# Gated graph mixing, skip LSTM and two routed expert layers

A Trainium2 kernel in raw Bass, and a series of changes to it. Each change is traced through the code, then its result is given.

The kernel keeps 64 token tiles in `X` and handles them in eight groups of eight. In the first phase PE mixes nodes with the adjacency matrix and runs the router's hidden layer, ACT copies PSUM banks and applies Gelu and Tanh, DVE finishes the residual and stores router logits, and Pool finishes most of the layer-norm statistics. Tokens are then scattered by expert into DRAM, SP streams them through the first expert layer, and Pool gathers the rows back before the graph layers, the LSTM steps and a second routed layer. Every engine has its own queue with explicit semaphores, and most waits are on a running count such as `rb.lg` at `b + 1`. PSUM banks and several SBUF regions are reused, so a count often marks both that data is ready and that a buffer is free.

## The inputs

The reference program's inputs, by name, type and shape:

~~~text
x: float32 [32, 256, 128]
adj: float32 [256, 256]
L0_gnn_bias_in: float32 [256, 128]
L0_gnn_bias_out: float32 [256, 128]
L0_gnn_gate_w_in: float32 [128, 1]
L0_gnn_gate_b_in: float32 [256, 1]
L0_gnn_gate_w_out: float32 [128, 1]
L0_gnn_gate_b_out: float32 [256, 1]
L0_gnn_loop_gate: float32 [128, 1]
L0_ffn_W1: float32 [128, 512]
L0_ffn_b1: float32 [512]
L0_ffn_Wg: float32 [512, 8]
L0_ffn_bg: float32 [8]
L0_ffn_Wd: float32 [8, 512, 128]
L0_ffn_bd: float32 [8, 128]
L1_gnn_Wg0: float32 [128, 128]
L1_gnn_bg0: float32 [128]
L1_gnn_Wg1: float32 [128, 128]
L1_gnn_bg1: float32 [128]
L1_gnn_Wih: float32 [4, 512, 128]
L1_gnn_Whh: float32 [4, 512, 128]
L1_gnn_bih: float32 [4, 512]
L1_gnn_bhh: float32 [4, 512]
L1_ffn_router_w: float32 [8, 128]
L1_ffn_w1: float32 [8, 341, 128]
L1_ffn_w2: float32 [8, 128, 341]
L1_ffn_w3: float32 [8, 341, 128]
~~~

## The kernel

This version passes the check below. Parts that the changes do not touch are left out, as marked.

~~~python
from contextlib import ExitStack, contextmanager
import concourse.bass as bass
from concourse import mybir
P = 128
F32 = mybir.dt.float32
I32 = mybir.dt.int32
U32 = mybir.dt.uint32
ALU = mybir.AluOpType
ACT = mybir.ActivationFunctionType
AX_X = mybir.AxisListType.X
PE_ENGINE = mybir.EngineType.PE
DVE_ENGINE = mybir.EngineType.DVE
SP_ENGINE = mybir.EngineType.SP
LN_EPS = 1e-5
RSQRT_MAGIC = 0x5F3759DF
TOPK_EPS = 1e-9
BANK = 512
QUAD = 32
def bcast(ap, axis, n):
    v = ap.unsqueeze(axis)
    shape = list(v.shape)
    shape[axis] = n
    return v.broadcast_to(shape)
class HiddenSems:
    def __init__(self, tr, xt, h, act, lg):
        self.tr, self.xt, self.h, self.act, self.lg = tr, xt, h, act, lg
class RouteSems(HiddenSems):
    def __init__(self, xn, tr, xt, h, act, lg, st, flat, ranks, ranks_sb, mask, tiles):
        super().__init__(tr, xt, h, act, lg)
        self.xn, self.st = xn, st
        self.flat, self.ranks, self.ranks_sb, self.mask, self.tiles = flat, ranks, ranks_sb, mask, tiles
@contextmanager
def pairs(eng, first, end):
    with eng.Fori(0, (end - first) // 2) as h:
        yield 2 * h + first
def build(nc, x, adj_t, bias_io, gate_w, gate_b, w1, b1, wg, bg, wd, bd, g0_w, g0_b, g1_w, g1_b, wih_t, whh_t, bih, bhh,
          router_t, up_t, down_t, out):
    TOK, D = x.shape
    NTILE = TOK // P
    N = adj_t.shape[0]
    MC = N // P
    E = router_t.shape[1]
    HID = w1.shape[1]
    KH = HID // P
    UP = up_t.shape[2] // 2
    KU = -(-UP // P)
    HC = UP // KU
    MAX_SKIP = wih_t.shape[0]
    GATES = 4
    assert D == P and E == 8 and MC == 2 and MAX_SKIP == 4 and HC * KU == UP
    HALVES = 2
    NH = NTILE // HALVES
    NSLOT0 = -(-(NH + E - 1) // 4) * 4
    NSLOT1 = -(-(2 * NH + E - 1) // 8) * 8
    with ExitStack() as ctx:
        def sb(name, shape, dt=F32):
            return ctx.enter_context(nc.sbuf_tensor("sb_" + name, shape, dt))
        def sem(name):
            return ctx.enter_context(nc.semaphore(name))
        DR = D + 4
        sorted_in = [nc.dram_tensor(f"sorted_in{h}", [NSLOT0 * P, D], F32, kind="Internal").ap() for h in range(HALVES)]
        sorted_out = [nc.dram_tensor(f"sorted_out{h}", [NSLOT0 * P, D], F32, kind="Internal").ap() for h in range(HALVES)]
        expert_in = [nc.dram_tensor(f"expert_in{h}", [NSLOT1 * P, DR], F32, kind="Internal").ap() for h in range(HALVES)]
        PADS = HALVES * NSLOT1 * P
        expert_out = nc.dram_tensor("expert_out", [PADS + 2 * TOK, D], F32, kind="Internal").ap()
        X = sb("X", [P, NTILE, D])
# ... lines 67 to 69 left out
        XN = R1[:, :].rearrange("p (t d) -> p t d", d=D)
        XR = R1[:, 0:NH * DR].rearrange("p (t d) -> p t d", d=DR)
        xn = [sb(f"xn{u}", [P, 8, D]) for u in range(2)]
        XS = sb("XS", [P, 2 * 8 * DR])
# ... lines 74 to 92 left out
        BIG = sb("BIG", [P, 4 * 2 * UP + E * KU * D])
# ... lines 94 to 107 left out
        ST = sb("ST", [P, NTILE, 6])
        MEAN = sb("MEAN", [P, NTILE])
        RSTD = sb("RSTD", [P, NTILE])
# ... lines 111 to 114 left out
        LG = sb("LG", [P, NTILE, E])
        NMR = sb("NMR", [P, NTILE])
        GT = sb("GT", [P, NTILE])
# ... lines 118 to 122 left out
        bank = [ctx.enter_context(nc.psum_tensor(f"bank{i}", [P, BANK], F32)) for i in range(8)]
# ... lines 124 to 133 left out
        NX = 8
# ... lines 135 to 158 left out
        WA_ALL, WB_ALL, W_ALL = 16 * len(loads_a), 16 * len(loads_b), 16 * len(loads_w)
        NA = NTILE // 8
# ... lines 161 to 165 left out
        LN_BATCHES = ((0, 1), (1, 4), (4, 8))
        GATE_BATCHES = ((0, 1), (1, 4), (4, 6), (6, 8))
        def gate_bank(g):
            return 6 if batch_of(g, GATE_BATCHES) == 1 else 7
        def batch_of(g, batches):
            return [g < end for first, end in batches].index(True)
# ... lines 172 to 176 left out
        ZW = 8 * D
# ... lines 178 to 183 left out
        def link(eng, ins):
            ins.then_inc(dve_step, 1)
            n_dve[0] += 1
            eng.wait_ge(dve_step, n_dve[0])
        def route_sems(tag):
            return RouteSems(*(sem(f"{tag}_{n}") for n in (
                "normed", "transposed", "copied", "hidden", "gelu", "logits", "staged",
                "softmax", "ranks", "ranks_copied", "mask", "tiles")))
        rb, rd = route_sems("b1"), route_sems("d1")
        b1_part, b1_part_sb = sem("b1_partial"), sem("b1_partial_sb")
        NG = NTILE // 4
        Ht = [view(R2, u * KH * BANK, KH, BANK) for u in range(2)]
        EH = E * NH
        part_sb = [view(R2, 2 * KH * BANK + 8 * EH + u * BANK, BANK) for u in range(2)]
        class RouteSpace:
            def __init__(self, region, at):
                self.oh = [view(region, at + k * EH, E, NH) for k in range(2)]
                self.mask, self.tot, self.cum, self.rank, self.w1, self.w2 = (
                    view(region, at + k * EH, E, NH) for k in range(2, 8))
                self.tcmp = view(region, at, NSLOT1, E)
# ... lines 204 to 209 left out
        def by_token(v):
            return v.rearrange("p e t -> p (e t)").rearrange("p (t e) -> p t e", e=E)
        def flat(v):
            return v.rearrange("p e t -> p (e t)")
# ... lines 214 to 226 left out
        F = R2
        WK = NH * P
# ... lines 229 to 245 left out
        RING = 8
# ... lines 247 to 254 left out
        NF = NH // 8
# ... lines 256 to 259 left out
        GH = NH // MC
        Fn = F[:, 0:N * GH].rearrange("p (n b) -> p n b", b=GH)
        Fb = F[:, 0:N * GH].rearrange("p (n b) -> p b n", b=GH)
        lstm_steps = []
        for p, parts in ((1, 8), (2, 4), (3, 4), (4, 2)):
            nw = N // p
            edges = [nw * i // parts for i in range(parts + 1)]
            for i in range(0, parts, 2):
                for t in range(p):
                    for s in range(2):
                        lstm_steps.append((p, t, s, edges[i + s], edges[i + s + 1] - edges[i + s]))
        NL = len(lstm_steps)
        assert all(cw * GH <= BANK for p, t, s, w0, cw in lstm_steps)
        def nodes_of(p, t, w0, cw):
            first = w0 * p + t
            return Fn[:, first:first + (cw - 1) * p + 1:p, :]
        def gates_of(t):
            return (0, 2, 1, 3) if t > 0 else (0, 2, 3)
        gates_before, sums_before = [0], [0]
        for step in lstm_steps:
            gates_before.append(gates_before[-1] + len(gates_of(step[1])))
            sums_before.append(sums_before[-1] + (step[1] > 0))
        def inputs_done(n):
            p, t, s, w0, cw = lstm_steps[n]
            done = [m + 1 for m in range(n) if lstm_steps[m][0] == p - 1 and lstm_steps[m][1] == p - 2
                    and lstm_steps[m][3] * (p - 1) < (w0 + cw) * p
                    and w0 * p < (lstm_steps[m][3] + lstm_steps[m][4]) * (p - 1)]
            return max(done) if done else 0
        def sweep(eng, first, end, body, ahead=2, more=False, behind=1):
            for g in range(first, first + ahead):
# ... lines 290 to 309 left out
        def wait_from(eng, semaphore, value):
            if not (isinstance(value, int) and value == 0):
                eng.wait_ge(semaphore, value)
# ... lines 313 to 319 left out
        def known_below(g, n):
            return isinstance(g, int) and g < n
        NGH = NG // HALVES
        NXH = NX // HALVES
# ... lines 324 to 327 left out
        def _(sp):
# ... lines 329 to 345 left out
            def rows_of(rows, g, n):
                return rows[bass.ds(g * (n * P), n * P), :].rearrange("(t p) d -> p t d", p=P)
            def b2_store(g, k, u):
                half = b2_half[1]
                sp.wait_ge(b2_yo, g + 1)
                sp.dma_start(rows_of(sorted_out[half], g - half * B2H, 4), yb[u]).then_inc(b2_out[u], 16)
            def b2_load(g, u):
                half = b2_half[0]
                if not known_below(g, 2):
                    sp.wait_ge(b2_tr, g - 1)
                sp.dma_start(xs[u][:, 0:4, :], rows_of(sorted_in[half], g - half * B2H, 4)).then_inc(b2_in[u], 16)
            b2_half = [0, 0]
            def b2_both(g, k, u):
                b2_load(g, u)
                b2_store(g - 2, k - 1, u)
            sp.wait_ge(s_scat[0][0], 16 * NH)
            b2_load(0, 0)
            b2_load(1, 1)
            for half in range(HALVES):
                first = half * B2H
                if half > 0:
                    sp.wait_ge(s_scat[0][half], 16 * NH)
                    b2_half[0] = half
                    for g in range(first, first + 2):
                        b2_both(g, g // 2, g % 2)
                b2_half[1] = half
                run_pairs(sp, first + 2, first + B2H, b2_both)
            for g in range(NB2 - 2, NB2):
                b2_store(g, g // 2, g % 2)
# ... lines 375 to 386 left out
            def d2_weights(g):
# ... lines 388 to 391 left out
                for j in range(8):
                    if g > 0:
                        sp.wait_ge(d2_h, 8 * g - 7 + j)
                    elif j == 4:
                        sp.wait_ge(l_g, HALVES * gates_before[NL])
                    sp.dma_start(wst[j], up_t[bass.ds(er[j], 1), :, :].rearrange("a p n -> p (a n)")).then_inc(d2_up_in[j], 16)
            def d3_load(half):
# ... lines 399 to 432 left out
        def _(pool):
            def step(ins):
                ins.then_inc(pool_step, 1)
                n_pool[0] += 1
                pool.wait_ge(pool_step, n_pool[0])
# ... lines 438 to 454 left out
            pool.iota(iota_s[:, :], [[1, NSLOT1]], base=0, channel_multiplier=0,
                      allow_small_or_imprecise_dtypes=True).then_inc(const_ready, 1)
            def ln_finish(lo, hi, negated, done):
                me, ve, mo, vo = (ST[:, lo:hi, i] for i in (1, 2, 4, 5))
                s, d, v, t = (ln_p[:, i, 0:hi - lo] for i in range(4))
                guess = ln_pi[:, 0:hi - lo]
                pool.tensor_tensor(s, me, mo, ALU.add)
                pool.tensor_tensor(d, me, mo, ALU.subtract)
                step(pool.tensor_tensor(v, ve, vo, ALU.add))
                pool.tensor_scalar(MEAN[:, lo:hi], s, 0.5, None, ALU.mult)
                pool.tensor_scalar(v, v, 1.0 / D, LN_EPS, ALU.mult, ALU.add)
                step(pool.tensor_scalar(d, d, 0.5, None, ALU.mult))
                step(pool.tensor_tensor(d, d, d, ALU.mult))
                step(pool.tensor_tensor(v, v, d, ALU.add))
                step(pool.tensor_scalar(guess, v.bitcast(I32), -0.5, float(RSQRT_MAGIC), ALU.mult, ALU.add))
                y = guess.bitcast(F32)
                for i in range(3):
                    step(pool.tensor_tensor(t, y, y, ALU.mult))
                    step(pool.tensor_tensor(t, t, v, ALU.mult))
                    step(pool.tensor_scalar(t, t, -0.5, 1.5, ALU.mult, ALU.add))
                    ins = pool.tensor_tensor(RSTD[:, lo:hi], y, t, ALU.mult)
                    if i < 2 or negated:
                        step(ins)
                    y = RSTD[:, lo:hi]
                if negated:
                    step(pool.tensor_tensor(t, MEAN[:, lo:hi], RSTD[:, lo:hi], ALU.mult))
                    ins = pool.tensor_scalar(NMR[:, lo:hi], t, -1.0, None, ALU.mult)
                ins.then_inc(done, 1)
            for first, end in LN_BATCHES:
                pool.wait_ge(a_st, end)
                ln_finish(8 * first, 8 * end, True, a_ln)
            for g in range(1, NA):
                pool.wait_ge(a_st2, g + 1)
                ln_finish(8 * g, 8 * g + 8, False, a_rstd)
            def scatter(layer, half, r, K):
                pool.wait_ge(r.tiles, half + 1)
                if half == 0:
                    pool.wait_ge(zeroed, ZEROS)
                rows, src = (sorted_in, XN[:, half * NH:(half + 1) * NH, :]) if layer == 0 else (expert_in, XR)
                for t in range(half * NH, (half + 1) * NH):
                    for k in range(K):
                        pool.indirect_dma_start(
                            out=rows[half], out_offset=bass.IndirectOffsetOnAxis(ap=dest_i[:, k, t:t + 1], axis=0),
                            in_=src[:, t - half * NH, :], in_offset=None).then_inc(s_scat[layer][half], 16)
            def gather(half):
                done = (half + 1) * B2H
                pool.wait_ge(b2_out[0], 16 * (done - done // 2))
                pool.wait_ge(b2_out[1], 16 * (done // 2))
                pool.wait_ge(s_scat[0][half], 16 * NH)
                for t in range(half * NH, (half + 1) * NH):
                    pool.indirect_dma_start(
                        out=XN[:, t, :], out_offset=None, in_=sorted_out[half],
                        in_offset=bass.IndirectOffsetOnAxis(ap=dest_i[:, 0, t:t + 1], axis=0)).then_inc(s_gath[t // 8], 16)
            def rows_home(i):
                pool.wait_ge(d2_yo, i + 1)
                pool.indirect_dma_start(
                    out=expert_out, out_offset=bass.IndirectOffsetOnAxis(ap=slot_row[:, i:i + 1], axis=0),
                    in_=yd[i // 8 % RING][:, i % 8, :], in_offset=None).then_inc(d2_out[i // 8 % RING], 16)
            for half in range(HALVES):
                scatter(0, half, rb, 1)
            for half in range(HALVES):
                gather(half)
            for half in range(HALVES):
# ... lines 518 to 521 left out
        def _(act):
            def copy_xt(r, g, u):
                act.wait_ge(r.tr, g + 1)
                act.activation(xt[u][:, 0:BANK], bank[u][:, :], ACT.Copy).then_inc(r.xt, 1)
            act.wait_ge(wa_in, WA_ALL)
            def z_norm(g):
                act.wait_ge(a_ln, batch_of(g, LN_BATCHES) + 1)
                for t in range(8 * g + 4, 8 * g + 8):
                    ins = act.activation(XN[:, t, :], X[:, t, :], ACT.Identity, scale=RSTD[:, t:t + 1], bias=NMR[:, t:t + 1])
                ins.then_inc(z_xn2, 1)
            def z_copy(g):
                if g >= 2:
                    act.wait_ge(z_z, g - 1)
                for h in range(2):
                    act.wait_ge(z_tr, 2 * g + h + 1)
                    act.activation(zt[g % 2][:, h * BANK:(h + 1) * BANK], bank[h][:, :], ACT.Copy).then_inc(z_xt, 1)
            def z_tanh(i):
                first, end = GATE_BATCHES[i]
                act.wait_ge(z_zb, i + 1)
                act.activation(th[:, 8 * first:8 * end, :], zb[:, 8 * first:8 * end, :], ACT.Tanh, scale=0.5).then_inc(z_th, 1)
            def a_gated(g, first, end):
                if first == 0:
                    act.wait_ge(z_s, batch_of(g, GATE_BATCHES) + 1)
                    if g > 0:
                        act.wait_ge(a_t1, g)
                for j in range(first, end):
                    t = 8 * g + j % 8
                    if j < 8:
                        ins = act.activation(q2[:, j, :], bias_sb[:, j % MC, 1, :], ACT.Copy, scale=sg[:, t, 1:2])
                    else:
                        ins = act.activation(q3[:, j - 8, :], XN[:, t, :], ACT.Copy, scale=sg[:, t, 2:3])
                    if j == 7:
                        ins.then_inc(a_c2, 1)
                    elif j == 15:
                        ins.then_inc(a_c3, 1)
# ... lines 557 to 569 left out
            def b1_copy(b):
                act.wait_ge(rb.tr, b + 1)
                act.activation(xt[b // 2 % 2][:, b % 2 * BANK:(b % 2 + 1) * BANK], bank[b % 2][:, :], ACT.Copy).then_inc(rb.xt, 1)
            def b1_gelu(b, c):
                act.wait_ge(rb.h, KH * b + c + 1)
                if c == 0 and b >= 2:
                    act.wait_ge(b1_part, b - 1)
                act.activation(Ht[b % 2][:, c, :], bank[2 + c % 2][:, :], ACT.Gelu, bias=b1_sb[:, c:c + 1]).then_inc(rb.act, 1)
            def b1_part_copy(b):
                act.wait_ge(b1_part, b + 1)
                if b >= 2:
                    act.wait_ge(rb.lg, b - 1)
                act.activation(part_sb[b % 2], bank[6][:, :], ACT.Copy).then_inc(b1_part_sb, 1)
            def route_copies(layer, r, half):
                w = space[layer, half]
                act.wait_ge(r.ranks, half + 1)
                act.activation(flat(w.rank), bank[1][:, 0:EH], ACT.Copy)
                act.activation(flat(w.tot), bank[1][:, EH:2 * EH], ACT.Copy).then_inc(r.ranks_sb, 1)
            def route_exp(layer, r, half):
                w = space[layer, half]
                act.wait_ge(r.flat, 2 * half + 1)
                act.activation(w.w1, w.w2, ACT.Exp).then_inc(r.flat, 1)
            b1_copy(0)
            b1_copy(1)
            z_norm(4)
            z_norm(5)
            for p in range(NA):
                g = p + 2
                for c in range(KH):
                    b1_gelu(2 * p, c)
                    if p < 2 and c == 1:
                        z_copy(4 + 2 * p)
                    if g < NA:
                        a_gated(g, *((0, 4), (4, 8), (8, 11), (11, 14))[c])
                    if c == 2 and p > 0:
                        b1_part_copy(2 * p - 1)
                for c in range(KH):
                    b1_gelu(2 * p + 1, c)
                    if c == 0 and g < NA:
                        a_gated(g, 14, 16)
                    if p < 2 and c == 0:
                        z_copy(5 + 2 * p)
                    if c == 1:
                        b1_part_copy(2 * p)
                        if p < 2:
                            z_tanh(2 + p)
                        if p == 0:
                            z_norm(6)
                            z_norm(7)
                    if c == 2 and p == NA // HALVES:
                        route_copies(0, rb, 0)
                    if c >= 2 and p + 1 < NA:
                        b1_copy(2 * p + c)
                if p == NA // HALVES:
                    route_exp(0, rb, 0)
            b1_part_copy(NG - 1)
            copy_xt(r2, 0, 0)
            def hidden_body(r, routed):
                def body(g, k, u, first, last):
                    for c in range(KH):
                        act.wait_ge(r.h, KH * g + c + 1)
                        if c == 0 and not known_below(g, 2):
                            act.wait_ge(r.lg, g - 1)
# ... lines 633 to 640 left out
            for half in range(HALVES):
# ... lines 642 to 655 left out
                for n, (p, t, s, w0, cw) in enumerate(lstm_steps):
                    c = cw * GH
                    steps0, gates0 = half * NL, half * gates_before[NL]
                    if n >= 2:
                        act.wait_ge(l_h, steps0 + n - 1)
                    for i, k in enumerate(gates_of(t)):
                        act.wait_ge(l_g, gates0 + gates_before[n] + i + 1)
# ... lines 663 to 665 left out
                    act.activation(tcs[s][:, 0:c], cst[s][:, 0:c], ACT.Tanh).then_inc(l_tc, 1)
                act.wait_ge(l_h, (half + 1) * NL)
                def turn(g0, h0):
                    for u in range(2):
# ... lines 670 to 672 left out
                turns(act, half, turn)
                act.wait_ge(t_x, (half + 1) * NGH)
                def turn(g0, h0):
                    for u in range(2):
# ... lines 677 to 702 left out
        def _(pe):
# ... lines 704 to 714 left out
            def z_transposes(g):
                for h in range(2):
                    pe.wait_ge((z_xn, z_xn2)[h], g + 1)
                    if g > 0:
                        pe.wait_ge(z_xt, 2 * g - 1 + h)
                    if g >= 4:
                        pe.wait_ge(rb.xt, 2 * ((g - 4) // 2) + h + 1)
                    for j in range(4):
                        tr = pe.transpose(bank[h][:, j * P:(j + 1) * P], XN[:, 8 * g + 4 * h + j, :], ident[:, :])
                    tr.then_inc(z_tr, 1)
# ... lines 725 to 730 left out
            def a_mix(g, nch):
                xv = XN[:, 8 * g:8 * g + 8, :].rearrange("p (b c) d -> p b c d", c=MC)
                pe.wait_ge(z_xn, g + 1)
                pe.wait_ge(z_xn2, g + 1)
                if g > 0:
                    pe.wait_ge(a_mul, g)
                for m in range(MC):
                    mm = pe.matmul(bank[4 + nch][:, :].rearrange("p (b d) -> p b d", d=D),
                                   adj_sb[:, m, nch * P:(nch + 1) * P], xv[:, :, m, :],
                                   start=(m == 0), stop=(m == MC - 1))
                mm.then_inc(a_mixed, 1)
            z_transposes(0)
            for nch in range(MC):
# ... lines 744 to 760 left out
            def hidden(r, g, u):
                pe.wait_ge(r.xt, g + 1)
                for c in range(KH):
                    if not known_below(g, 1):
                        pe.wait_ge(r.act, KH * (g - 1) + c + 1)
                    pe.matmul(bank[2 + c][:, :], w1_sb[:, c * P:(c + 1) * P], xt[u][:, 0:BANK],
                              start=True, stop=True).then_inc(r.h, 1)
            def rank(layer, r, half):
                m = flat(space[layer, half].mask)
                pe.wait_ge(r.mask, half + 1)
                pe.matmul(bank[1][:, 0:EH], before[:, :], m, start=True, stop=True)
                pe.matmul(bank[1][:, EH:2 * EH], ones[:, :], m, start=True, stop=True).then_inc(r.ranks, 1)
            def b1_transposes(b):
                pe.wait_ge(rb.xn, b // 2 + 1)
                pe.wait_ge(z_xt, min(8 + 4 * (b // 2), 2 * NA) - 1 + b % 2)
                if b >= 2:
                    pe.wait_ge(rb.xt, b - 1)
# ... lines 778 to 780 left out
            def b1_up(b, c):
                n = KH * b + c
                if c == 0:
                    pe.wait_ge(rb.xt, b + 1)
                if n >= 2:
                    pe.wait_ge(rb.act, n - 1)
                pe.matmul(bank[2 + c % 2][:, :], w1_sb[:, c * P:(c + 1) * P], xt[b // 2 % 2][:, b % 2 * BANK:(b % 2 + 1) * BANK],
                          start=True, stop=True).then_inc(rb.h, 1)
            def b1_partial(b):
                if b > 0:
                    pe.wait_ge(b1_part_sb, b)
                else:
                    pe.wait_ge(z_zb, 2)
                for c in range(KH):
                    pe.wait_ge(rb.act, KH * b + c + 1)
                    mm = pe.matmul(bank[6][c * QUAD:(c + 1) * QUAD, :], wg_sb[:, c, :], Ht[b % 2][:, c, :],
                                   start=True, stop=True, tile_position=(0, c * QUAD))
                mm.then_inc(b1_part, 1)
            def b1_logits(b):
                pe.wait_ge(b1_part_sb, b + 1)
                if b > 0:
                    pe.wait_ge(rb.st, b)
                if b in (0, 2):
                    pe.wait_ge(z_zb, 3 + b // 2)
                for j in range(4):
                    mm = pe.matmul(bank[7][:, j * E:(j + 1) * E], part_sb[b % 2][:, j * P:(j + 1) * P], pick[:, :],
                                   start=True, stop=True)
                mm.then_inc(rb.lg, 1)
            pe.wait_ge(wb_in, WB_ALL)
            pe.wait_ge(bga_ready, 1)
            for b in range(2):
                b1_transposes(b)
            for p in range(NA):
                b = 2 * p
                b1_up(b, 0)
                if p + 2 < NA:
                    a_mix(p + 2, 0)
                b1_up(b, 1)
                if p + 2 < NA:
                    a_mix(p + 2, 1)
                if p < 2:
                    z_transposes(4 + b)
                b1_up(b, 2)
                if p > 0:
                    b1_partial(b - 1)
                b1_up(b, 3)
                if p > 0:
                    b1_logits(b - 1)
                if p == 1:
                    pe.wait_ge(rb.st, b)
                if p < 2:
                    z_products(4 + b)
                    z_transposes(5 + b)
                b1_up(b + 1, 0)
                b1_up(b + 1, 1)
                b1_partial(b)
                if p < 2:
                    z_products(5 + b)
                b1_up(b + 1, 2)
                if p == NA // HALVES:
                    rank(0, rb, 0)
                if p + 1 < NA:
                    b1_transposes(b + 2)
                b1_up(b + 1, 3)
                if p == NA // HALVES:
                    pe.wait_ge(rb.ranks_sb, 1)
                if p + 1 < NA:
# ... lines 848 to 850 left out
            b1_logits(NG - 1)
            pe.wait_ge(rb.xt, NG)
            pe.wait_ge(a_mul, NA)
            pe.wait_ge(rb.st, NG)
            pe.wait_ge(w_in, W_ALL)
            transposes4(0, 0, r2, xs, (b2_in[0], 16))
            def b2_pe(g, k, u, first, last):
# ... lines 858 to 867 left out
                for c in range(KH):
                    pe.wait_ge(b2_act, KH * g + c + 1)
                    for j in range(4):
                        mm = pe.matmul(bank[6 + u][:, j * P:(j + 1) * P], Ht[u][:, c, j * P:(j + 1) * P],
# ... lines 872 to 875 left out
            for half in range(HALVES):
                if half == 0:
                    pe.wait_ge(b2_yo, NB2)
                def turn(g0, h0):
# ... lines 880 to 886 left out
                    for u in range(2):
                        pe.wait_ge(c1_axc, g0 + u + 1)
                        pe.matmul(bank[4 * u + 1][:, :], g0_sb[:, :], axt[u], start=True, stop=True).then_inc(c1_h, 1)
                    for u in range(2):
                        pe.wait_ge(c1_hr, g0 + u + 1)
# ... lines 892 to 903 left out
                turns(pe, half, turn)
                pe.wait_ge(c1_f, (half + 1) * NGH)
                pe.wait_ge(c1_zc, (half + 1) * NGH)
                for n, (p, t, s, w0, cw) in enumerate(lstm_steps):
                    c = cw * GH
# ... lines 909 to 912 left out
                    if t == 0 and inputs_done(n) > 0:
                        pe.wait_ge(l_h, steps0 + inputs_done(n))
                    for k in gates_of(t):
                        mm = pe.matmul(bank[4 * s + k][:, 0:c].rearrange("p (w b) -> p w b", b=GH),
# ... lines 917 to 919 left out
                    if t > 0:
                        pe.wait_ge(l_h, steps0 + n - 1)
                        for k in gates_of(t):
                            pe.matmul(bank[4 * s + k][:, 0:c], whh_sb[:, p - 1, k * P:(k + 1) * P],
# ... lines 924 to 931 left out
                turns(pe, half, turn)
                pe.wait_ge(t_x, (half + 1) * NGH)
                def turn(g0, h0):
                    for u in range(2):
# ... lines 936 to 999 left out
        def _(dve):
            def L(ins):
                link(dve, ins)
            def ln_finish(lo, hi):
                me, ve, mo, vo = (ST[:, lo:hi, i] for i in (1, 2, 4, 5))
                s, d, v, t = (ln_t[:, i, 0:hi - lo] for i in range(4))
                dve.tensor_tensor(s, me, mo, ALU.add)
                dve.tensor_tensor(d, me, mo, ALU.subtract)
                L(dve.tensor_tensor(v, ve, vo, ALU.add))
                dve.tensor_scalar(MEAN[:, lo:hi], s, 0.5, None, ALU.mult)
                dve.tensor_scalar(v, v, 1.0 / D, LN_EPS, ALU.mult, ALU.add)
                L(dve.tensor_tensor(d, d, d, ALU.mult))
                L(dve.scalar_tensor_tensor(v, d, 0.25, v, ALU.mult, ALU.add))
                guess = ln_i[:, 0:hi - lo]
                L(dve.tensor_scalar(guess, v.bitcast(I32), -0.5, float(RSQRT_MAGIC), ALU.mult, ALU.add))
                y = guess.bitcast(F32)
                for i in range(3):
                    L(dve.tensor_tensor(t, y, y, ALU.mult))
                    L(dve.scalar_tensor_tensor(t, t, -0.5, v, ALU.mult, ALU.mult))
                    L(dve.scalar_tensor_tensor(RSTD[:, lo:hi], t, 1.5, y, ALU.add, ALU.mult))
                    y = RSTD[:, lo:hi]
# ... lines 1021 to 1025 left out
            def z_stats(g):
                dve.wait_ge(x_in[g], 16)
                for t in range(8 * g, 8 * g + 8):
                    ins = dve.bn_stats(ST[:, t, :], X[:, t, :])
                ins.then_inc(a_st, 1)
            def norm_tiles(first, end, done):
                for t in range(first, end):
                    ins = dve.tensor_scalar(XN[:, t, :], X[:, t, :], MEAN[:, t:t + 1], RSTD[:, t:t + 1], ALU.subtract, ALU.mult)
                ins.then_inc(done, 1)
            def z_norm(g):
                dve.wait_ge(a_ln, batch_of(g, LN_BATCHES) + 1)
                norm_tiles(8 * g, 8 * g + 4, z_xn)
            def z_gate(i):
                first, end = GATE_BATCHES[i]
                lo, hi, n = 8 * first, 8 * end, 8 * (end - first)
                dve.wait_ge(z_z, end)
                dve.tensor_tensor(zb[:, lo:hi, :].rearrange("p (b c) k -> p b c k", c=MC),
                                  bank[gate_bank(first)][:, 3 * lo:3 * hi].rearrange("p (b c k) -> p b c k", c=MC, k=3),
                                  bcast(gb_sb[:, :, :], 1, n // MC), ALU.add).then_inc(z_zb, 1)
                dve.wait_ge(z_th, i + 1)
                dve.tensor_scalar(sg[:, lo:hi, :], th[:, lo:hi, :], 0.5, 0.5, ALU.mult, ALU.add).then_inc(z_s, 1)
                dve.wait_ge(z_s, i + 1)
                dve.tensor_tensor(us[:, lo:hi], sg[:, lo:hi, 0], sg[:, lo:hi, 1], ALU.add).then_inc(z_us, 1)
            def a_scaled(g):
                dve.wait_ge(a_mixed, MC * g + MC)
                dve.wait_ge(z_us, batch_of(g, GATE_BATCHES) + 1)
                dve.wait_ge(a_c2, g + 1)
                for j in range(8):
                    ins = dve.scalar_tensor_tensor(t1[:, j, :], bias_sb[:, j % MC, 0, :], sg[:, 8 * g + j, 0:1], q2[:, j, :],
                                                   ALU.mult, ALU.add)
                ins.then_inc(a_qs, 1)
                dve.wait_ge(a_qs, g + 1)
                for j in range(8):
                    ins = dve.scalar_tensor_tensor(t1[:, j, :], bank[4 + j % MC][:, j // MC * D:(j // MC + 1) * D],
                                                   us[:, 8 * g + j:8 * g + j + 1], t1[:, j, :], ALU.mult, ALU.add)
                ins.then_inc(a_mul, 1)
            def a_finish(g):
                dve.wait_ge(a_mul, g + 1)
                dve.wait_ge(a_c3, g + 1)
                dve.tensor_tensor(t1, t1, q3, ALU.add).then_inc(a_t1, 1)
                dve.wait_ge(a_t1, g + 1)
                xv = X[:, 8 * g:8 * g + 8, :]
                dve.scalar_tensor_tensor(xv, t1, 0.0, xv, ALU.max, ALU.add).then_inc(a_x, 1)
                dve.wait_ge(a_x, g + 1)
                for t in range(8 * g, 8 * g + 8):
                    ins = dve.bn_stats(ST[:, t, :], X[:, t, :])
                ins.then_inc(a_st2, 1)
            def b1_norm(g):
                if g == 0:
                    dve.wait_ge(a_st2, 1)
                    ln_finish(0, 8)
                else:
                    dve.wait_ge(a_rstd, g)
                norm_tiles(8 * g, 8 * g + 8, rb.xn)
            def b1_store(b):
                dve.wait_ge(rb.lg, b + 1)
                dve.tensor_tensor(LG[:, 4 * b:4 * b + 4, :], bank[7][:, 0:4 * E].rearrange("p (j e) -> p j e", e=E),
                                  bcast(bg_sb[:, :], 1, 4), ALU.add).then_inc(rb.st, 1)
            dve.wait_ge(const_ready, 1)
            z_stats(0)
            z_stats(1)
            z_stats(2)
            z_norm(0)
            for g in range(3, 6):
                z_stats(g)
            dve.wait_ge(wa_in, WA_ALL)
            z_gate(0)
            z_stats(6)
            z_stats(7)
            for g in range(1, 4):
                z_norm(g)
            a_scaled(0)
            a_finish(0)
            dve.wait_ge(wb_in, WB_ALL)
            dve.wait_ge(row_sums, 1)
            dve.tensor_scalar(bga_sb[:, :], bank[3][:, 0:N], g0b_sb[:, 0:1], None, ALU.mult).then_inc(bga_ready, 1)
            b1_norm(0)
            z_norm(4)
            z_norm(5)
            z_gate(1)
            a_scaled(1)
            a_finish(1)
            half_now = [0]
            def norm_rows(r, g, u, ns):
                normalise(g, 4, xn[u][:, 0:4, :], r.xn, ns, 2 * g)
                dve.wait_ge(r.xn, g + 1)
                dve.tensor_copy(XR[:, bass.ds(4 * (g - half_now[0] * NGH), 4), 0:D], xn[u][:, 0:4, :]).then_inc(ns, 1)
            def route(r, half, ns):
                g0 = half * NGH
                for g in range(g0, g0 + 2):
                    norm_rows(r, g, g % 2, ns)
                def body(g, k, u, first, last):
                    if not last:
# ... lines 1119 to 1122 left out
                    dve.tensor_copy(LG[:, bass.ds(4 * g, 4), :],
                                    bank[6 + u][:, 0:4 * E].rearrange("p (j e) -> p j e", e=E)).then_inc(r.st, 1)
                sweep(dve, g0, g0 + NGH - 2, body, 2, more=True)
                for g in range(g0 + NGH - 2, g0 + NGH):
                    body(g, g // 2, g % 2, False, True)
            class Places:
                def __init__(self, layer, half, r, K, nslot):
                    self.w, self.half, self.r, self.K, self.nslot = space[layer, half], half, r, K, nslot
                    self.lo, self.hi = half * NH, (half + 1) * NH
                def begin(self):
                    w, r, half = self.w, self.r, self.half
                    lg = LG[:, self.lo:self.hi, :]
                    top, key, e_of_t = wts[:, 0, :], wts[:, 1, :], "p e t -> p t e"
                    dve.wait_ge(r.st, (half + 1) * NGH)
                    L(dve.tensor_reduce(top, lg, AX_X, ALU.max))
                    dve.tensor_tensor(by_token(w.w2), lg, bcast(top, 2, E), ALU.subtract).then_inc(r.flat, 1)
                    lg_e = lg.rearrange("p t e -> p e t")
                    for k in range(self.K):
                        if k == 1:
                            L(dve.scalar_tensor_tensor(w.cum, w.oh[0], -3e38, lg_e, ALU.mult, ALU.add))
                            lg_e = w.cum
                            L(dve.tensor_reduce(top, w.cum.rearrange(e_of_t), AX_X, ALU.max))
                        L(dve.tensor_tensor(w.oh[k], lg_e, bcast(top, 1, E), ALU.is_equal))
                        L(dve.tensor_tensor(w.oh[k], w.oh[k], bcast(rank_e[:, :], 2, NH), ALU.mult))
                        L(dve.tensor_reduce(key, w.oh[k].rearrange(e_of_t), AX_X, ALU.max))
                        if k == 0 and self.K == 2:
                            dve.tensor_scalar(wts[:, 2, :], key, -1.0, float(E), ALU.mult, ALU.add)
                        L(dve.tensor_tensor(w.oh[k], bcast(rank_e[:, :], 2, NH), bcast(key, 1, E), ALU.is_equal))
                    if self.K == 2:
                        ins = dve.tensor_tensor(w.mask, w.oh[0], w.oh[1], ALU.add)
                    else:
                        ins = dve.tensor_copy(w.mask, w.oh[0])
                    ins.then_inc(r.mask, 1)
# ... lines 1156 to 1197 left out
                def finish(self):
# ... lines 1199 to 1206 left out
                    dve.wait_ge(self.r.tiles, half + 1)
                def part(self, i):
                    if i == 0:
                        self.weights()
                    elif i == 1:
                        self.counts()
                    elif i == 2:
                        self.places()
                    elif i == 3:
                        self.finish()
            in_b = [Places(0, half, rb, 1, NSLOT0) for half in range(HALVES)]
            assert NH <= NL - 3 and HALVES == 2
            in_d = [Places(1, half, rd, 2, NSLOT1) for half in range(HALVES)]
            for p in range(NA):
                if p > 0:
                    b1_store(2 * p - 1)
                if p == NA // HALVES:
                    in_b[0].begin()
                if p + 2 < NA:
                    a_scaled(p + 2)
                if p + 1 < NA:
                    b1_norm(p + 1)
                if p < 2:
                    z_gate(2 + p)
                if p == 0:
                    z_norm(6)
                    z_norm(7)
                if p + 2 < NA:
                    a_finish(p + 2)
                if p > NA // HALVES and p <= NA // HALVES + 2:
                    in_b[0].part(2 * (p - NA // HALVES) - 2)
                    in_b[0].part(2 * (p - NA // HALVES) - 1)
                b1_store(2 * p)
            b1_store(NG - 1)
            in_b[1].begin()
            dve.wait_ge(w_in, W_ALL)
            L(dve.tensor_tensor(lb_sb[:, :], bih_sb[:, :], bhh_sb[:, :], ALU.add))
            def b3_tile(t):
                if t % 8 == 0:
                    dve.wait_ge(s_gath[t // 8], 16 * 8)
                dve.scalar_tensor_tensor(X[:, t, :], XN[:, t, :], GT[:, t:t + 1], X[:, t, :], ALU.mult,
                                         ALU.add).then_inc(b3_x, 1)
                if t % 2 == 1:
                    dve.wait_ge(b3_x, t + 1)
                    for q in (t - 1, t):
                        dve.bn_stats(ST[:, q, :], X[:, q, :]).then_inc(b3_t, 1)
            def b3_finish(half):
                dve.wait_ge(b3_t, (half + 1) * NH)
                ln_finish(half * NH, (half + 1) * NH)
            def b2_dve(g, k, u, first, last):
                tile_list = tile_e[:, :, :].rearrange("a h s -> a (h s)")
# ... lines 1258 to 1276 left out
            for half in range(HALVES):
                def turn(g0, h0):
# ... lines 1279 to 1281 left out
                    for u in range(2):
                        dve.wait_ge(c1_h, g0 + u + 1)
                        wait_from(dve, c1_hr, g0)
                        dve.tensor_tensor(hb[u].rearrange("p (b n) -> p b n", n=N),
# ... lines 1286 to 1295 left out
                for n, (p, t, s, w0, cw) in enumerate(lstm_steps):
# ... lines 1297 to 1303 left out
                    else:
                        dve.tensor_tensor(gi, gi, gg, ALU.mult).then_inc(l_ig, 1)
                        dve.wait_ge(l_act, seen + 3)
                        dve.tensor_tensor(gf, gf, cc, ALU.mult).then_inc(l_ig, 1)
                        dve.wait_ge(l_ig, 2 * (half * sums_before[NL] + sums_before[n]) + 2)
                        dve.tensor_tensor(cc, gi, gf, ALU.add).then_inc(l_c, 1)
                    dve.wait_ge(l_act, seen + len(gates_of(t)))
                    dve.wait_ge(l_tc, steps0 + n + 1)
                    if t == p - 1:
                        dve.tensor_tensor(nodes_of(p, t, w0, cw), go.rearrange("p (w b) -> p w b", b=GH),
                                          tc.rearrange("p (w b) -> p w b", b=GH), ALU.mult).then_inc(l_h, 1)
                    else:
                        dve.tensor_tensor(hst[s][:, 0:c], go, tc, ALU.mult).then_inc(l_h, 1)
                    if half > 0 and n % 2 == 1:
                        in_d[half - 1].part(n // 2)
# ... lines 1319 to 1333 left out
                turns(dve, half, turn)
                dve.wait_ge(t_ln, (half + 1) * NGH)
                ln_finish(half * NH, (half + 1) * NH)
                dve.wait_ge(t_x, (half + 1) * NGH)
                half_now[0] = half
                dve.wait_ge(s_scat[1][0] if half > 0 else s_gath[NX - 1], 32 * NH if half > 0 else 16 * 8)
                route(rd, half, nsd)
                in_d[half].begin()
# ... lines 1342 to 1390 left out
def layouts(i):
    import numpy as np
    c = np.ascontiguousarray
    N = i["adj"].shape[0]
    E, H, C = i["L1_ffn_w1"].shape
# ... lines 1396 to 1415 left out
def kernel(**inputs):
# ... lines 1417 to 1422 left out
    aps = [nc.dram_tensor(name, a.shape, mybir.dt.from_np(a.dtype), kind="ExternalInput").ap()
           for name, a in arrays.items()]
    out = nc.dram_tensor("out", arrays["x"].shape, F32, kind="ExternalOutput").ap()
# ... lines 1426 to 1429 left out
~~~

## The check

Each version is built for the chip and then run in the instruction-level simulator with its race detector on. The run must end, and the outputs must be finite and agree with the reference within bounds. A version can fail by a data race (a PSUM bank conflict among them), a semaphore race, a deadlock, NaN or inf, wrong values, a read of memory that it has not written, or a refusal by the build. The simulator fills memory that was never written with NaN and refuses most reads of bytes that still belong to an earlier tile.

## Change 1, to the kernel above

~~~diff
--- before.py
+++ after.py
@@ -1071,9 +1071,9 @@
                     ins = dve.bn_stats(ST[:, t, :], X[:, t, :])
                 ins.then_inc(a_st2, 1)
             def b1_norm(g):
-                if g == 0:
-                    dve.wait_ge(a_st2, 1)
-                    ln_finish(0, 8)
+                if g in (0, NA - 1):
+                    dve.wait_ge(a_st2, g + 1)
+                    ln_finish(8 * g, 8 * g + 8)
                 else:
                     dve.wait_ge(a_rstd, g)
                 norm_tiles(8 * g, 8 * g + 8, rb.xn)
~~~

The change makes `b1_norm(NA - 1)` wait on `a_st2` and call the Vector engine's `ln_finish` for the last group, where it waited on `a_rstd`. Two things are to be checked: whether the Vector queue issues the `a_finish` that brings `a_st2` to `NA` ahead of this wait, and whether every pair of writes to the last group's `MEAN` and `RSTD` columns is ordered.

`NA` is 8. DVE issues `a_finish(0)` and `a_finish(1)` ahead of its loop and `a_finish(p + 2)` in iterations 0 to 5, each ending in `ins.then_inc(a_st2, 1)`. `b1_norm(7)` is called in iteration 6, behind all eight, so its wait for 8 is met.

The Pool loop `for g in range(1, NA)` still includes `g` = 7. There it passes `pool.wait_ge(a_st2, g + 1)`, also 8, and its `ln_finish` writes `MEAN[:, 56:64]` once and `RSTD[:, 56:64]` three times. DVE's new `ln_finish(56, 64)` writes the same columns. The last Pool count DVE awaits ahead of that call is `a_rstd` at 6, in `b1_norm(6)`, which covers Pool only through `g` = 6.

One increment of `a_st2` therefore releases both engines, and the Trainium skill's architecture page says engines run in parallel and synchronize only through semaphores. The two `MEAN` writes have no order. Nor do the `RSTD` writes: an early Pool iterate can land after DVE's final one, while `norm_tiles` reads it.

Verdict: it fails with a data race.

Result: the version failed with a data race.

~~~text
RaceCondition: Single-core race (core 0)
WRITE(sb_MEAN) without proper synchronization with prior op WRITE(sb_MEAN) which is Pool instruction #221, but this WRITE is only synchronized with Pool instructions through #217.
Prior Instruction I-1887 :  PL TensorScalarPtr wait:S[pool_step]>=160 out=[dt.float32@sb_MEAN_set+56:[[64, 128], [1, 8]]] in=[dt.float32@sb_ln_p_set:[[128, 128], [1, 8]], 0.5] op0=AluOpType.mult reverse0=False op1=AluOpType.bypass reverse1=False apply_transpose=False is_tensor_scalar_addr=False is_scalar_tensor_tensor=False is_tensor_tensor_scan=False negate_second_output=False 
[cut]
~~~

## Change 2, to the kernel above

~~~diff
--- before.py
+++ after.py
@@ -270,6 +270,7 @@
                         lstm_steps.append((p, t, s, edges[i + s], edges[i + s + 1] - edges[i + s]))
         NL = len(lstm_steps)
         assert all(cw * GH <= BANK for p, t, s, w0, cw in lstm_steps)
+        SCATTER_STEP = 8
         def nodes_of(p, t, w0, cw):
             first = w0 * p + t
             return Fn[:, first:first + (cw - 1) * p + 1:p, :]
@@ -359,6 +360,7 @@
                 b2_load(g, u)
                 b2_store(g - 2, k - 1, u)
             sp.wait_ge(s_scat[0][0], 16 * NH)
+            sp.wait_ge(a_t1, NA)
             b2_load(0, 0)
             b2_load(1, 1)
             for half in range(HALVES):
@@ -483,7 +485,7 @@
             for first, end in LN_BATCHES:
                 pool.wait_ge(a_st, end)
                 ln_finish(8 * first, 8 * end, True, a_ln)
-            for g in range(1, NA):
+            for g in range(1, NA - 1):
                 pool.wait_ge(a_st2, g + 1)
                 ln_finish(8 * g, 8 * g + 8, False, a_rstd)
             def scatter(layer, half, r, K):
@@ -601,7 +603,7 @@
                         z_copy(4 + 2 * p)
                     if g < NA:
                         a_gated(g, *((0, 4), (4, 8), (8, 11), (11, 14))[c])
-                    if c == 2 and p > 0:
+                    if c == (0 if p == NA // HALVES else 2) and p > 0:
                         b1_part_copy(2 * p - 1)
                 for c in range(KH):
                     b1_gelu(2 * p + 1, c)
@@ -813,9 +815,13 @@
             for p in range(NA):
                 b = 2 * p
                 b1_up(b, 0)
+                if p == NA // HALVES:
+                    b1_partial(b - 1)
                 if p + 2 < NA:
                     a_mix(p + 2, 0)
                 b1_up(b, 1)
+                if p == NA // HALVES:
+                    b1_logits(b - 1)
                 if p + 2 < NA:
                     a_mix(p + 2, 1)
                 if p < 2:
~~~

The change ends the Pool `ln_finish` loop one group earlier, makes SP wait on `a_t1`, moves one `b1_part_copy`, adds `b1_partial` and `b1_logits` calls at `p == NA // HALVES`, and defines `SCATTER_STEP`. Two things are to be checked: whether `a_rstd` reaches the count that `b1_norm(NA - 1)` awaits, and whether `b1_part` and `rb.lg` still rise once per `b`.

With `NA` = 8, `for g in range(1, NA - 1)` makes six Pool calls that increment `a_rstd`, while `b1_norm(7)` still waits for 7. That count is never reached, but the wait stands in DVE's iteration 6, after what follows.

At `p == 4` PE issues `b1_partial(7)` and `b1_logits(7)` early. The `if p > 0:` calls remain, so both are issued again after `b1_up(8, 2)` and `b1_up(8, 3)`. `b1_part` and `rb.lg` thus rise twice for `b` = 7. The first `b1_logits(7)` releases DVE's `b1_store(7)`, which reads `bank[7][:, 0:4 * E]`.

The second `b1_logits(7)` writes those same columns. Its waits are `b1_part_sb` at 8, met by the first call, and `rb.st` at 7, which covers only `b1_store(6)`. In between, PE waits for `a_mul` at 6 and `rb.act` up to 34, both reachable without `b1_store(7)`. The PE write and the DVE read of bank 7 are unordered, which the Trainium skill's PSUM page describes as a bank collision between two engines.

Verdict: it fails with a data race.

Result: the version failed with a data race.

~~~text
PsumBankConflict: PSUM bank conflict (core 0): PE WRITE(bank7) and the earlier DVE READ(bank7) both use PSUM bank 7, partitions 0-31, and nothing orders them: the earlier instruction is DVE instruction #330 and engine PE is only synchronized with DVE instructions through #329. Two engines may not access one 2048-byte PSUM bank within the same 32-partition quadrant at the same time, reads included and whether or not their bytes overlap (here partitions 0-127 on DVE and 0-127 on PE): the bank is one single-ported RAM per partition and the hardware does not arbitrate. On trn2 the NEFF runs to completion and NRT reports TRAINIUM_NC_ERROR_TYPE_PSUM_COLLISION (NRT_EXEC_COMPLETED_WITH_ERR, code 1004), a colliding read can return corrupted data and a colliding Activation or DVE write is mostly dropped; measured for every pairing of a PE write, an Activation read or write and a DVE read or write in one block, clean across quadrants and across banks. Order the two with a semaphore wait, or put them on different banks. (neuron-cc's scheduler fences such pairs, in a pass concourse does not run; Tile serializes the accesses to each PSUM bank.)
[cut]
~~~

## Change 3, to the kernel above

~~~diff
--- before.py
+++ after.py
@@ -359,6 +359,7 @@
                 b2_load(g, u)
                 b2_store(g - 2, k - 1, u)
             sp.wait_ge(s_scat[0][0], 16 * NH)
+            sp.wait_ge(a_t1, NA)
             b2_load(0, 0)
             b2_load(1, 1)
             for half in range(HALVES):
@@ -483,7 +484,7 @@
             for first, end in LN_BATCHES:
                 pool.wait_ge(a_st, end)
                 ln_finish(8 * first, 8 * end, True, a_ln)
-            for g in range(1, NA):
+            for g in range(1, NA - 1):
                 pool.wait_ge(a_st2, g + 1)
                 ln_finish(8 * g, 8 * g + 8, False, a_rstd)
             def scatter(layer, half, r, K):
~~~

The change makes SP wait for `a_t1` to reach `NA` before the first `b2_load`, and ends the Pool loop that calls `ln_finish` after `a_st2` one group earlier. Two things are to be checked: whether `a_t1` can reach `NA` without anything that depends on the loads behind the new wait, and whether `a_rstd` reaches every count that `b1_norm` waits for.

`a_t1` rises once in each `a_finish`. DVE issues calls 0 and 1 ahead of its loop and 2 to 7 in iterations 0 to 5, so the count comes to 8, which is `NA`. The waits in `a_scaled` and `a_finish` are on `a_mixed`, `z_us`, `a_c2`, `a_qs`, `a_mul`, `a_c3`, `a_t1` and `a_x`; none is raised by the loads behind SP's new wait. The first place holds.

`a_rstd` rises once per Pool call `ln_finish(8 * g, 8 * g + 8, False, a_rstd)`. With `for g in range(1, NA - 1)` those calls have `g` = 1 to 6, so it ends at 6. For `g` above 0 `b1_norm(g)` waits for `g`, and DVE's iteration 6 calls `b1_norm(7)`, which waits for 7.

Pool has by then left the loop for `scatter(0, half, rb, 1)`, and no later call raises `a_rstd`. DVE stays there, so `rb.xn` stays at 7. PE's `b1_transposes(14)` waits for 8, and ACT's `b1_copy(14)` waits on PE. The `in_b[0].part` calls of iteration 6 stand behind DVE's wait too, and the run cannot end.

Verdict: it deadlocks.

Result: the version deadlocked.

~~~text
DeadlockException: Deadlock detected!
simulate(): machine quiescent with 20 timeline(s) still parked — deadlock:
  core 0 I-112: parked on SemWait { wait: SyncWait { sync_type: semaphore, id: 165, ant_name: Some("b_scattered0"), wait_mode: sem_ge_imm, wait_value: Some(512), wait_reg: None }, receive_overhead_ns: 0 }
  core 0 I-13692: parked on SemWait { wait: SyncWait { sync_type: semaphore, id: 134, ant_name: Some("a_rstd_pool"), wait_mode: sem_ge_imm, wait_value: Some(7), wait_reg: None }, receive_overhead_ns: 7 }
  core 0 I-13693: parked on DeviceAcquire { device: Engine { engine: DVE, component: WAIT_STAGE }, role: OTHER, parts: DeviceParts { mask: 65535, mode: 0 } }
  core 0 I-13694: parked on DeviceAcquire { device: Engine { engine: DVE, component: WAIT_STAGE }, role: OTHER, parts: DeviceParts { mask: 65535, mode: 0 } }
[cut]
~~~
